# A change to a kernel

A Trainium2 kernel in raw Bass. Each change is traced through the code before it is run; then its result is given, and at the end why.

## The inputs

From the reference program:

~~~python
kernel_name = 'mk_conv_seq_d2_conv_nchw256_8379a1'
_drawn_inputs = setup_inputs
def setup_inputs(seed: int = 0):
    np.random.seed(seed)
    _w = jnp.asarray
    def _rec_inputs():
        import jax
        import jax.numpy as jnp
        _gk = jax.random.key(seed)
        x = -0.0002928 + 1 * jax.random.normal(jax.random.fold_in(_gk, 1), (4, 256, 64, 64), jnp.float32)
        return x
    x = _rec_inputs()
    def _L0_conv_setup():
        import jax, jax.numpy as jnp
        import numpy as np
        from jax import lax
        B, C, H, W = (4, 256, 64, 64)
        DN = ('NCHW', 'OIHW', 'NCHW')
        key = jax.random.key(seed)
        k1, k2, k3, k4, k5 = jax.random.split(key, 5)
        x = jax.random.normal(k1, (B, C, H, W), dtype=jnp.float32)
        w1 = jax.random.normal(k2, (128, C, 7, 7), dtype=jnp.float32) * 0.02
        b1 = jax.random.normal(k3, (128,), dtype=jnp.float32) * 0.02
        w2 = jax.random.normal(k4, (49, 128, 1, 1), dtype=jnp.float32) * 0.02
        b2 = jax.random.normal(k5, (49,), dtype=jnp.float32) * 0.02
        return {'x': x, 'w1': w1, 'b1': b1, 'w2': w2, 'b2': b2}
    _L0_conv_all = _L0_conv_setup()
    _L0_conv_in = {k: v for k, v in _L0_conv_all.items() if k in ('w1', 'b1', 'w2', 'b2', )}
    del _L0_conv_all
    def _L1_conv_setup():
        import jax, jax.numpy as jnp
        import numpy as np
        LN_EPS = 1e-05
        key = jax.random.key(seed)
        k0, k1, k2, k3, k4 = jax.random.split(key, 5)
        B_, F_, H_, T_ = (8, 256, 64, 512)
        S = 32
        x = jax.random.normal(k0, (B_, F_, H_, T_), dtype=jnp.float32)
        A = 0.1 * jax.random.normal(k1, (S, S), dtype=jnp.float32)
        Bvec = 0.1 * jax.random.normal(k2, (S,), dtype=jnp.float32)
        Cmat = 0.1 * jax.random.normal(k3, (S, F_), dtype=jnp.float32)
        D = 0.1 * jax.random.normal(k4, (F_,), dtype=jnp.float32)
        ln_w = jnp.ones((F_,), dtype=jnp.float32)
        ln_b = jnp.zeros((F_,), dtype=jnp.float32)
        return {'x': x, 'A': A, 'Bvec': Bvec, 'Cmat': Cmat, 'D': D, 'ln_w': ln_w, 'ln_b': ln_b}
    _L1_conv_all = _L1_conv_setup()
    _L1_conv_in = {k: v for k, v in _L1_conv_all.items() if k in ('A', 'Bvec', 'Cmat', 'D', 'ln_w', 'ln_b', )}
    del _L1_conv_all
    return {
        "x": x,
        "L0_conv_w1": _L0_conv_in["w1"],
        "L0_conv_b1": _L0_conv_in["b1"],
        "L0_conv_w2": _L0_conv_in["w2"],
        "L0_conv_b2": _L0_conv_in["b2"],
        "L1_conv_A": _L1_conv_in["A"],
        "L1_conv_Bvec": _L1_conv_in["Bvec"],
        "L1_conv_Cmat": _L1_conv_in["Cmat"],
        "L1_conv_D": _L1_conv_in["D"],
        "L1_conv_ln_w": _L1_conv_in["ln_w"],
        "L1_conv_ln_b": _L1_conv_in["ln_b"],
    }
def setup_inputs(seed=0):
    import zlib
    import numpy as np
    out = dict(_drawn_inputs(seed))
    spreads = {'L1_conv_ln_w': (1.0, 0.2), 'L1_conv_ln_b': (0.0, 0.1)}
    factors = {'L0_conv_b1': 8.0, 'L0_conv_b2': 3.067}
    for name, (base, spread) in spreads.items():
        noise = np.random.default_rng([zlib.crc32(name.encode()), seed]).standard_normal(out[name].shape)
        drawn = base * np.exp(spread * noise) if base else spread * noise
        out[name] = jnp.asarray(drawn.astype(out[name].dtype))
    for name, factor in factors.items():
        out[name] = (out[name] * factor).astype(out[name].dtype)
    return out
~~~

## The kernel

This version passes the check below. Parts that the changes do not touch are left out, as marked.

~~~python
from contextlib import ExitStack
import concourse.bass as bass
from concourse import mybir
F32 = mybir.dt.float32
F16 = mybir.dt.float16
U32 = mybir.dt.uint32
ALU = mybir.AluOpType
ACT = mybir.ActivationFunctionType
AX = mybir.AxisListType.X
ABSMAX = bass.bass_isa.ReduceOp.absmax
P = 128
BATCH, CH, HEIGHT, WIDTH = 4, 256, 64, 64
HALVES = CH // P
# ... lines 14 to 18 left out
ROWS, COLS = HEIGHT // 2, WIDTH // 2
# ... lines 20 to 23 left out
TILES = 2 * (ROWS // 4)
TROWS, TCOLS = 8, 16
XROWS, XTILES = ROWS // TROWS, COLS // TCOLS
STAGES = XROWS * XTILES
BROWS = TROWS + 2 * PAD
BCOLS = TCOLS + PAD
BANK = 512
LO = 64
# ... lines 32 to 34 left out
SEL_AT = K7 * TCOLS + TCOLS - 1
SEL_STEP = SEL_AT + (K7 - 1) * TCOLS + K7
SEL_WIDTH = (len(SEL_TAPS) - 1) * SEL_STEP + 2 * SEL_AT + (K7 - 1) * TCOLS + K7
SEL_DONE = 2 * len(SEL_TAPS) + 1
SPREAD = tuple(((c, None), (c + 1, None)) for c in range(0, TCOLS, 2))
# ... lines 40 to 43 left out
WIN = ROWS // 4
# ... lines 45 to 66 left out
SETS = 13
# ... lines 68 to 70 left out
STREAMS = {"A0": (0, 32, 0), "A1": (64, 96, 0), "A2": (0, 32, 1), "B0": (32, 64, 0), "B1": (32, 48, 1)}
# ... lines 72 to 77 left out
TILE = 32
# ... lines 79 to 94 left out
def conv_seq_kernel(nc, x, w1, b1, w2, b2, A, Bvec, Cmat, D, ln_w, ln_b, out):
    with ExitStack() as ctx:
        def sb(name, shape, dt=F32):
            return ctx.enter_context(nc.sbuf_tensor(name, shape, dt))
        def sem(name):
            return ctx.enter_context(nc.semaphore(name))
        xv = x.rearrange("b (h p) (r e) w -> b e h p r w", p=P, e=2)
        ov = out.rearrange("b (h p) (r e) w -> b e h p r w", p=P, e=2)
        id32 = sb("id32", [P, P])
        id16 = sb("id16", [P, P], F16)
        sel = sb("sel", [P, SEL_WIDTH], F16)
        ones = sb("ones", [P, P])
        eps = sb("eps", [P, 1])
        mask = sb("mask", [P, 1])
        W = sb("W", [P, SETS, BLOCK_STEPS, 2 * REL], F16)
        bias = sb("bias", [P, 1])
        winv = sb("winv", [P, 1])
        yc = sb("yc", [P, HALVES, WIDTH])
        dcol = sb("dcol", [P, HALVES])
        lnw = sb("lnw", [P, HALVES])
        lnb = sb("lnb", [P, HALVES])
        raw0 = sb("raw0", [P, HALVES, PROWS, WIDTH])
        R = [sb(f"R{i}", [P, BUFFER_WINS[i], HALVES, WIDTH]) for i in range(6)]
        V = [sb(f"V{i}", [P, 2, 2, WIN + 1, HALVES, COLS], F16) for i in range(RING)]
        Z = sb("Z", [P, 2, WIN, 4, COLS])
        ev = sb("ev", [P, BANK])
        amx = sb("amx", [P, 2, HALVES])
        aall = sb("aall", [P, 2, HALVES])
        sc = sb("sc", [P, 2, 8])
        with ExitStack() as early:
            def tmp(name, shape, dt=F32):
                return early.enter_context(nc.sbuf_tensor(name, shape, dt))
            def ptmp(name, shape):
                return early.enter_context(nc.psum_tensor(name, shape, F32))
# ... lines 129 to 136 left out
            b2row = tmp("b2row", [1, TAPS])
            gmax = tmp("gmax", [P, HALVES * GROUPS])
            tops = tmp("tops", [P, HALVES + 1])
            mrow = tmp("mrow", [HALVES + 1, 1])
            mdiag = tmp("mdiag", [HALVES + 1, HALVES + 1])
            wsc = tmp("wsc", [P, 10])
            powA = tmp("powA", [STATE, 2, 2, STATE])
            states = tmp("states", [STATE, WIDTH])
            cm = tmp("cm", [STATE, CH])
            pst = ptmp("pst", [P, 2, BANK])
# ... lines 147 to 153 stand in the diff
        xs = sb("xs", [P, HALVES * TROWS * 2 * TCOLS])
        band = sb("band", [P, 2, 2 * XROWS, BROWS, 2 * BCOLS], F16)
        tg = sb("tg", [P, HALVES, 16, WIDTH])
        o = sb("o", [P, 2, HALVES, 16, WIDTH])
        chs = sb("chs", [P, 2 * BANK])
        ds = sb("ds", [P, HALVES])
        E = chs[:, 0:16 * TAPS].rearrange("p (i k) -> p i k", k=TAPS)
        raw = (raw0, raw1)
# ... lines 162 to 167 stand in the diff
        wk = ctx.enter_context(nc.psum_tensor("wk", [P, 2, BANK], F32))
        ms16 = ms[:].bitcast(F16)
        cv16 = cv[:].bitcast(F16)
        last_banks = [wk[:, 0, :], wk[:, 1, :]] + [cv[:, i, :] for i in range(4)]
        spread_out = lambda m, s: spread_bank(m, s)[:, 0:2 * XROWS * BROWS * 4].rearrange(
            "p (n e c) -> p n e c", e=2, c=2)
        edge_out = lambda m, s: spread_bank(m, s)[:, 0:2 * XROWS * BROWS * len(SPREAD[s])].rearrange(
            "p (n c) -> p n c", c=len(SPREAD[s]))
        def band_step(low, s):
            rows = band[:, low].rearrange("p n r x -> p (n r) x")
            if s < TCOLS // 2:
                return rows.rearrange("p n (y z) -> p n y z", z=2)[:, :, s:s + 12:11, :]
            first = TCOLS if s == TCOLS // 2 else TCOLS + len(SPREAD[s - 1])
            return rows[:, :, first:first + len(SPREAD[s])]
        sum_of_step = lambda m, s: (spread_out if s < TCOLS // 2 else edge_out)(m, s)
        spread_bank = lambda m, r: last_banks[r % 6] if m == LAST else wk[:, r % 2, :]
        apply_bank = lambda m, y: last_banks[(0, 1, 4, 5, 2, 3, 0, 1)[y]] if m == LAST else wk[:, y % 2, :]
# ... lines 185 to 196 left out
        w_high, w_low = sem("w_high"), sem("w_low")
# ... lines 198 to 201 left out
        xs_in = [sem("tile_rows_in_0"), sem("tile_rows_in_1"), sem("tile_rows_in_2")]
# ... lines 203 to 210 left out
        y_done, xs_made, t_made = sem("y_done"), sem("xs_made"), sem("t_made")
# ... lines 212 to 215 left out
        ln_done, rstd, normed, affine = sem("ln_done"), sem("rstd"), sem("normed"), sem("affine_done")
        o_free = sem("out_dma")
# ... lines 218 to 222 left out
        xt_done, xt_high, xt_low = sem("x_turned"), sem("x_turned_high"), sem("x_turned_low")
# ... lines 224 to 236 left out
        def v_array(n, a, low):
            return slot(n, a)[:, low, :, 0:ARRAY_WINS[a]].rearrange("p w t h c -> p w t (h c)")
        def v_flat(n, a, low):
            return slot(n, a)[:, low, :, 0:ARRAY_WINS[a]].rearrange("p w t h c -> p w (t h c)")
# ... lines 241 to 245 left out
        def comp_row(h, row):
            i = next(i for i, rows in enumerate(COMP_GROUPS) if row in rows)
# ... lines 248 to 250 left out
        GN = P * K7
        products = lambda h, i: (unused[:, 4096:4096 + GROUPS * GN], w1raw[:, 0, 0:GROUPS * GN])[h][:, i * GN:i * GN + GN]
        quarter = lambda t, i, h: t[:, i // 2, h, 8 * (i % 2):8 * (i % 2) + 8, :].rearrange("p r w -> p (r w)")
        square_of = lambda i, h: R[i][:].rearrange("p t h w -> p (t h w)")[:, h * BANK:(h + 1) * BANK]
        applied_scale = lambda n: 6 + n // 2 % 2
        column = lambda a: a.rearrange("(p o) -> p o", o=1)
        block = ctx.enter_context(nc.Block())
        @block.sync
        def _(sp):
# ... lines 260 to 273 stand in the diff
                             w1.rearrange("m (h c) a b -> h m (c a b)", h=HALVES)[h]).then_inc(s_w1[h], 16)
                sp.dma_start(raw0[:, h, PAD:PAD + ROWS, :], xv[0, 0, h]).then_inc(first_in[h], 16)
            sp.wait_ge(s_comp, HALVES * GROUPS)
            sp.wait_ge(s_gmax, HALVES * GROUPS)
            for g in range(3):
                for h in range(HALVES):
# ... lines 280 to 290 stand in the diff
                    sp.dma_start(ov[BATCH - 1, 1, h, :, 8 * i:8 * i + 8, :],
                                 o[:, i // 2, h, 8 * (i % 2):8 * (i % 2) + 8, :]).then_inc(o_free, 16)
            sp.wait_ge(o_free, 64 * UNITS + 16 * HALVES * QUARTERS)
        @block.gpsimd
        def _(pool):
            def amax(n, par):
                pool.wait_ge(amax_part, 2 * n + 2)
                nc.gpsimd.partition_all_reduce(aall[:, par, :], amx[:, par, :], P, ABSMAX).then_inc(amax_all, 1)
            def difference(buffer, par, j):
# ... lines 300 to 339 left out
            def border(rows):
                for r in (0, PAD + ROWS):
                    nc.gpsimd.memset(rows[:, :, r:r + PAD, :], 0.0).then_inc(s_border, 1)
            def constants():
                for n, t in enumerate((id32, id16)):
# ... lines 345 to 351 left out
            def selections():
                nc.gpsimd.memset(sel[:, :], 0.0).then_inc(s_sel, 1)
                for n, base in enumerate((0, -LO)):
                    pool.wait_ge(s_sel, len(SEL_TAPS) * n + 1)
                    for s, (v0, v1) in enumerate(SEL_TAPS):
                        at = s * SEL_STEP + SEL_AT
                        v = sel[:, at:at + K7 * TCOLS].rearrange("p (u c) -> p u c", u=K7)[:, :, v0:v1]
# ... lines 359 to 394 left out
        def _(pe):
            def startup_read():
                pe.wait_ge(s_wcp, HALVES * ROW_COPIES)
                pe.wait_ge(s_u, HALVES * ROW_SUMS)
            def conv(n, first, last, cold=False):
                for d in range(first, last):
                    b, s = d // DSTEPS, 2 * (d % DSTEPS)
                    if d % DSTEPS == 0:
                        pe.wait_ge(vlo, ARRAYS * n + BLOCK_ARRAYS[b])
                        if cold:
                            pe.wait_ge(w_low, 2 * BLOCK_PARTS[b])
                        if cold and b == 0:
# ... lines 407 to 416 left out
                    for g, t, kind, later in ROUNDS:
                        total, a, ws, t0 = BLOCKS[b][g]
                        k0, k1, low = STREAMS[kind]
# ... lines 420 to 422 left out
                        to = cv[TILE * t:TILE * t + k1 - k0, bank_of(n)[total], :]
                        ins = pe.matmul(to.rearrange("p (w t c) -> p w t c", w=2, c=COLS)[:, :, :, c0:c1],
                                        W[:, ws, h * K7 + v, k0:k1],
                                        slot(n, a)[:, low, :, t0:t0 + WIN, h, c0 + v - PAD:c1 + v - PAD],
                                        skip_group_check=True, tile_position=(0, TILE * t),
                                        start=(b == SUM_FIRST[total] and s == 0 and (g, t) not in begun),
                                        stop=(b == SUM_LAST[total] and s == BLOCK_STEPS - 2 and not left[g, t]))
                        begun.add((g, t))
                    if d % DSTEPS == DSTEPS - 1:
                        ins.then_inc(conv_done, 1)
            ROUNDS_LEFT = {(g, t): sum(1 for r in ROUNDS if r[:2] == (g, t)) for g in (X, Y) for t in range(4)}
# ... lines 434 to 440 stand in the diff
                    ins = pe.transpose(wk[:, t // 4, (t % 4) * P:(t % 4 + 1) * P],
                                       Z[:, w, t].rearrange("p k c -> p (k c)"), id32[:, :])
                ins.then_inc(lt_ready, 1)
            def turn_attention(m, g):
                pe.wait_ge(soft, SOFT * m + SOFT)
                pe.wait_ge(normed, 4 * m + 4)
                for t in range(4):
                    for w in range(2):
                        c = w * 4 * P + t * P
                        ins = pe.transpose(ms16[:, g, c:c + P], HL[:, w * WIN + 4 * g + t, :], id16[:, :])
                ins.then_inc(ht_ready, 1)
            def spread(m, r):
# ... lines 453 to 457 left out
                for k, (c, edge) in enumerate(SPREAD[r]):
                    v = 3 - c if c < PAD else c - 6 if c > TCOLS - PAD - 1 else 0
                    for row in range(BROWS):
                        f = v * SEL_STEP + (BROWS - 1 - row) * TCOLS + BCOLS - 1 - c
                        last = row + TROWS * (XROWS - 1) + 1
                        if edge is None:
                            to = sum_of_step(m, r).rearrange("p (w j r) e c -> p w j r e c", w=2, j=XROWS)[:, :, :, row, :, k]
                            attention = AT[:, :, row:last:TROWS, c:c + TCOLS + 1:TCOLS]
                        else:
                            to = sum_of_step(m, r).rearrange("p (w j r) c -> p w j r c", w=2, j=XROWS)[:, :, :, row, k]
                            attention = AT[:, :, row:last:TROWS, c + TCOLS * edge]
                        ins = pe.matmul(to, sel[:, f:f + P], attention, start=True, stop=True)
                ins.then_inc(sel_done, 1)
            def apply(m, y):
# ... lines 472 to 477 stand in the diff
                    pe.wait_ge(xs_made, 8 * m + y - 1)
                begin = True
                out_rows = apply_bank(m, y).rearrange("p (r c) -> p r c", c=COLS)
                last = (XROWS // 2 if q == 0 else XROWS - 1, XTILES - 1)
                for j in range(XROWS):
                    r0, r1 = max(TROWS * j - PAD, 16 * q), min(TROWS * j + TROWS + PAD, 16 * q + 16)
                    if r0 >= r1:
                        continue
# ... lines 486 to 492 stand in the diff
                            begin = False
                ins.then_inc(y_done, 1)
            def sums_of_columns():
                for e in range(2):
                    ins = pe.matmul(ms[LO * e:LO * e + LO, 0, :], ones[:, 0:LO], chs[:, e * BANK:(e + 1) * BANK],
                                    tile_position=(0, LO * e), skip_group_check=True, start=True, stop=True)
                return ins
            def mean(m, q):
                pe.wait_ge(os_made, 2 * m + q + 1)
                if q:
                    pe.wait_ge(normed, 4 * m + 6)
                sums_of_columns().then_inc(mean_done, 1)
            def variance(m, q):
# ... lines 506 to 526 stand in the diff
                if m:
                    variance(m - 1, 1)
                turn_logits(m, 0)
                conv(n, 3, 5)
                turn_logits(m, 1)
                conv(n, 5, 19)
                turn_attention(m, 0)
                turn_attention(m, 1)
                conv(n, 19, 21)
# ... lines 536 to 548 left out
                spread(m, 9)
                conv(n, 27, 30)
                apply(m, 0)
                apply(m, 1)
                apply(m, 2)
                apply(m, 3)
                apply(m, 4)
                apply(m, 5)
                conv(n, 30, 33)
# ... lines 558 to 576 stand in the diff
                pe.matmul(pst[0:STATE, 0, 0:n], powA[:, j % 2, 1, :], states[:, 0:n], start=True, stop=True)
                pe.matmul(pst[0:STATE, 0, 64:96], powA[:, j % 2, 1, :], powA[:, j % 2, 0, :], start=True, stop=True)
                pe.matmul(pst[0:STATE, 0, 128:160], powA[:, j % 2, 0, :], powA[:, j % 2, 1, :],
                          start=True, stop=True).then_inc(s_pow, 1)
            def product(g):
                h, i = g // GROUPS, g % GROUPS
                if i == 0:
                    pe.wait_ge(s_w2s, 4)
                    pe.wait_ge(s_w1[h], 16)
                w1h = w1raw[:, h, :].rearrange("m (c t) -> m c t", t=TAPS)
                for a in range(CHUNKS):
                    if g:
                        pe.wait_ge(s_pcopy, CHUNKS * (g - 1) + a + 1)
                    for e, u in enumerate(COMP_GROUPS[i]):
                        ins = pe.matmul(pprod[LO * e:LO * e + LO, a, 0:LO * K7].rearrange("p (c v) -> p c v", v=K7),
                                        w2t[:, :], w1h[:, LO * a:LO * a + LO, u * K7:u * K7 + K7],
                                        tile_position=(0, LO * e), skip_group_check=True, start=True, stop=True)
                    ins.then_inc(s_prod, 1)
            def composite(g):
# ... lines 596 to 601 left out
                for v in range(K7):
                    last = pe.transpose(pcomp[:, g % 2, v * P:v * P + k],
                                        products(h, i)[0:k, :].rearrange("p (c v) -> p v c", v=K7)[:, v, :],
                                        id32[0:k, 0:k])
                last.then_inc(s_comp, 1)
            def turn_w2():
                pe.wait_ge(s_ident, 2)
                pe.wait_ge(s_w2, 16)
                pe.transpose(pst[:, 1, 0:TAPS], w2raw[:, :], id32[0:TAPS, 0:TAPS]).then_inc(s_w2t, 1)
            def turn_a():
                pe.wait_ge(s_scan_in, 48)
                pe.transpose(pst[0:STATE, 0, 0:STATE], powA[:, 0, 0, :], id32[0:STATE, 0:STATE]).then_inc(s_at, 1)
            def turn_maxima():
                pe.wait_ge(amax_part, 2)
                pe.wait_ge(s_gmax, HALVES * GROUPS + 1)
                pe.transpose(pst[0:HALVES + 1, 1, XM:XM + P], tops[:, :], id32[:, :]).then_inc(s_xturn, 1)
# ... lines 618 to 628 left out
            def scan_outputs():
                pe.wait_ge(s_powc, 3 * SCAN_STEPS + 1)
                for h in range(HALVES):
                    last = pe.matmul(pst[:, 0, h * WIDTH:(h + 1) * WIDTH], cm[:, h * P:(h + 1) * P], states[:, :],
                                     start=True, stop=True)
                last.then_inc(s_yc, 1)
# ... lines 635 to 659 left out
            product(6)
            composite(5)
            product(7)
            composite(6)
            composite(7)
            keep_warm(0)
            turn_maxima()
            spread_maxima()
            scan_outputs()
# ... lines 669 to 688 stand in the diff
            pe.wait_ge(late_cleared, 3)
            for n in range(1, UNITS):
                unit(n, n % 2)
            m = UNITS - 1
            variance(m - 1, 1)
# ... lines 694 to 700 stand in the diff
                                       Z[:, w, t].rearrange("p k c -> p (k c)"), id32[:, :])
                ins.then_inc(lt_ready, 1)
            def keep_running(w):
                if w == 0:
                    pe.wait_ge(l_soft, 2)
                if w == 3:
                    pe.wait_ge(normed, 4 * m + 4)
                bank = ms[:, 0, :] if w == 3 else wk[:, 0, :]
                for _ in range(IDLE_MATMULS[w]):
                    pe.matmul(bank[:, 0:5 * 2 * REL], id16[:, :], W[:, 0, 0:5, :].rearrange("p s k -> p (s k)"),
                              start=True, stop=True)
            def last_attention(w):
                pe.wait_ge(l_soft, (16, 20)[w])
                for t in range(WIN):
                    ins = pe.transpose(cv16[:, 2 + w, t * P:(t + 1) * P], HL[:, w * WIN + t, :], id16[:, :])
                ins.then_inc(ht_ready, 1)
# ... lines 717 to 731 left out
            def last_mean_half(i, h):
                pe.wait_ge(l_res, 6 + 2 * h)
                ins = pe.matmul(mean_bank(i), ones[:, :], quarter(o, i, h), start=(h == 0), stop=(h == 1),
                                skip_group_check=True)
                if h:
                    ins.then_inc(q_mean, 1)
            def last_variance(i):
# ... lines 739 to 746 left out
                for k, part in enumerate(parts):
                    ins = pe.matmul(var_bank(i), ones[:, :], part, start=(k == 0), stop=(k == len(parts) - 1))
                ins.then_inc(q_var, 1)
# ... lines 750 to 763 left out
        def _(act):
            def v_high(n, par, a, cold=False):
                if not (cold and a < RING):
# ... lines 767 to 770 left out
                nc.scalar.activation(v_array(n, a, 0), array(a), ACT.Identity, scale=sc[:, par, 3:4]).then_inc(vhi, 1)
            def sum_copy(n, par, s, dst, steps):
# ... lines 773 to 779 left out
                nc.scalar.activation(dst, summed(n, s), ACT.Identity, bias=add, scale=sc[:, par, 5:6]).then_inc(z_evac, 1)
# ... lines 781 to 786 left out
            def bound(n, par, h):
                act.wait_ge(raw_in[par], 16 * n + (16 if par else 0))
                if n == 1:
                    act.wait_ge(w_low, 2 * SETS)
                if h:
                    act.wait_ge(amax_part, 2 * n + 1)
                elif n >= 2:
                    act.wait_ge(ss_made, 2 * (n - 2))
                nc.scalar.activation(tg[:].rearrange("p h r w -> p (h r w)"),
                                     raw[par][:, h, PAD:PAD + ROWS, :].rearrange("p r w -> p (r w)"), ACT.Abs,
                                     accum_out=amx[:, par, h:h + 1]).then_inc(amax_part, 1)
            def fetch_rows(n, g):
# ... lines 799 to 812 stand in the diff
                for i in range(first, last):
                    nc.scalar.activation(E[:, i, :], E[:, i, :], ACT.Exp, bias=st[:, 1, i:i + 1],
                                         accum_out=st[:, 2, i:i + 1]).then_inc(exp_done, 1)
            def attention_high(m):
                act.wait_ge(soft, SOFT * m + 10)
                nc.scalar.copy(HL[:, :, 0:TAPS], E[:, :, :]).then_inc(hl_hi, 1)
            def turned_attention(m, g):
                act.wait_ge(ht_ready, 2 * m + g + 1)
# ... lines 821 to 826 stand in the diff
                q, h, w = y // 4, y // 2 % 2, y % 2
                if y == 0:
                    act.wait_ge(o_free, 64 * m + 64)
                act.wait_ge(y_done, 8 * m + y + 1)
                nc.scalar.activation(o[:, q, h, :, w:WIDTH:2], wk[:, y % 2, :].rearrange("p (r c) -> p r c", c=COLS),
                                     ACT.Identity, scale=sc[:, par, applied_scale(m):applied_scale(m) + 1]
                                     ).then_inc(xs_made, 1)
            def gelu(m, q, h):
                act.wait_ge(t_made, 4 * m + 2 * q + h + 1)
# ... lines 836 to 856 left out
            SPREAD = ((ms[0:LO, 1, :], ms[LO:P, 0, :]), (ms[LO:P, 1, :], ms[LO:P, 0, :]), (ms[LO:P, 0, :], ms[0:LO, 0, :]))
# ... lines 858 to 863 left out
            def scale_shift(m, q, h):
                act.wait_ge(normed, 4 * m + 2 * q + h + 5)
                nc.scalar.activation(o[:, q, h], o[:, q, h], ACT.Identity, bias=lnb[:, h:h + 1],
                                     scale=lnw[:, h:h + 1]).then_inc(affine, 1)
            def unit(n, par, nxt=True):
# ... lines 869 to 902 left out
                fetch_rows(n, 0)
                fetch_rows(n, 1)
                fetch_rows(n, 2)
# ... lines 906 to 910 left out
                if nxt:
                    v_high(n + 1, other, 0)
                attended(m, other, 3)
                gelu(m, 0, 0)
                gelu(m, 0, 1)
                attended(m, other, 4)
                attended(m, other, 5)
                gelu(m, 1, 0)
                attended(m, other, 6)
# ... lines 920 to 948 stand in the diff
                    act.wait_ge(amax_part, 2)
                    act.wait_ge(s_wscale, 11)
                    act.wait_ge(s_comp, GROUPS)
                for s in PART_ORDER[first:last]:
                    src, scale, step = weight_source(s)
                    if step:
                        act.wait_ge(s_u, step)
                    else:
                        act.wait_ge(s_wcp, HALVES * ROW_COPIES)
# ... lines 958 to 968 left out
            for dst, src in ((lnw, ln_w), (lnb, ln_b)):
                for h in range(HALVES):
                    act.dma_start(dst[:, h:h + 1], column(src[h * P:(h + 1) * P])).then_inc(o_free, 16)
# ... lines 972 to 1041 left out
            product_bound(6)
            first_bound(1)
            product_bound(7)
            weights_high(0, 1)
            v_high(0, 0, 0, cold=True)
            weights_high(1, 2)
            v_high(0, 0, 1, cold=True)
            v_high(0, 0, 2, cold=True)
            weights_high(2, 4)
            v_high(0, 0, 3, cold=True)
# ... lines 1052 to 1085 stand in the diff
            for n in range(1, UNITS - 1):
                unit(n, n % 2)
            unit(7, 1, nxt=False)
            m = UNITS - 1
            def last_exponentials(w):
                act.wait_ge(l_soft, 5 * w + 5)
                of = E[:, w * WIN:(w + 1) * WIN].rearrange("p i k -> p (i k)")
                nc.scalar.activation(of, of, ACT.Exp).then_inc(l_exp, 1)
            def last_high(w):
                act.wait_ge(l_soft, (14, 19)[w])
# ... lines 1096 to 1150 left out
        def _(dve):
# ... lines 1152 to 1216 left out
            def v_low(n, par, a):
                dve.wait_ge(vhi, ARRAYS * n + a + 1)
                dve.wait_ge(row_made, ROW_STEPS * n + ARRAY_READY[a])
                nc.vector.scalar_tensor_tensor(out=v_flat(n, a, 1), in0=array_flat(a), scalar=sc[:, par, 3:4],
                                               in1=v_flat(n, a, 0), op0=ALU.mult, op1=ALU.subtract).then_inc(vlo, 1)
            def scales(n, par):
                dve.wait_ge(amax_all, n + 1)
                s = lambda c, k=1: sc[:, par, c:c + k]
# ... lines 1225 to 1232 left out
                                        ALU.mult).then_inc(scale_steps, 1)
                dve.wait_ge(scale_steps, SCALES * n + 3)
                nc.vector.tensor_scalar(s(3), s(2), X_SCALE, None, ALU.mult).then_inc(scale_steps, 1)
                dve.wait_ge(scale_steps, SCALES * n + 5)
            def logit_scales(n, par):
                if not n:
                    dve.wait_ge(s_mask, 2)
                nc.vector.tensor_scalar(sc[:, par, 4:5], sc[:, par, 1:2], winv[:, :], 1 / X_SCALE, ALU.mult,
                                        ALU.mult).then_inc(scale_steps, 1)
# ... lines 1242 to 1251 stand in the diff
                dve.wait_ge(conv_done, NBLOCKS * n + SUM_LAST[s] + 1)
                dve.wait_ge(z_step, ZSTEPS * n + steps)
                nc.vector.scalar_tensor_tensor(out=out, in0=summed(n, s, p0, p1), scalar=sc[0:p1 - p0, par, scale:scale + 1],
                                               in1=other, op0=ALU.mult, op1=op).then_inc(z_step, 1)
            def fold_in(n, par, row, s, steps):
                add_sum(n, par, row, s, row, ALU.add, steps, p0=3 * TILE, p1=P)
            def combine(n, out, a, factor, b, op, steps):
                dve.wait_ge(z_step, ZSTEPS * n + steps)
                nc.vector.scalar_tensor_tensor(out=out, in0=a, scalar=factor, in1=b, op0=ALU.mult,
# ... lines 1261 to 1274 left out
            def logits_rows(n, first):
                if first:
# ... lines 1277 to 1289 left out
            def gather_taps(m, w):
# ... lines 1291 to 1294 left out
                a = wk[:].rearrange("p b (t e k) -> p (b t) k e", e=P // TA, k=TA)[:, :, :, 0:2]
                nc.vector.tensor_reduce(dst[:, :, 0:TA], a, AX, ALU.add).then_inc(soft, 1)
                b = wk[:].rearrange("p b (t e k) -> p (b t) k e", e=P // TB, k=TB)[:, :, :, 4:8]
# ... lines 1298 to 1321 left out
            def gelu_args(m, q, h, nxt=True):
                dve.wait_ge(xs_made, 8 * m + 4 * q + 2 * h + 2)
# ... lines 1324 to 1346 left out
            def unit(n, par, nxt=True):
# ... lines 1348 to 1400 left out
                    make_u2(n + 1, other)
                gelu_args(m, 0, 1)
                residual(m, 0, 0)
                residual(m, 0, 1)
                gelu_args(m, 1, 0)
                logits_2(n, par)
                residual(m, 1, 0)
                gelu_args(m, 1, 1)
                logits_rows(n, True)
# ... lines 1410 to 1436 stand in the diff
            def add_row(h, out, product, factor, other, op, after):
                if after:
                    dve.wait_ge(s_u, ROW_SUMS * h + after)
                flat3 = lambda a: a.rearrange("p (v k) -> p v k", v=K7)
                nc.vector.scalar_tensor_tensor(out=flat3(out), in0=product, scalar=factor, in1=flat3(other), op0=ALU.mult,
                                               op1=op).then_inc(s_u, 1)
            def row_sums(h, row):
                g, p = comp_row(h, row)
                u, w = lambda i: ut[:, i, h, :], lambda r: wc[:, r, h, :]
# ... lines 1446 to 1468 left out
            def maximum_rows():
# ... lines 1470 to 1472 left out
                nc.vector.tensor_scalar(mdiag[:, :], id32[0:HALVES + 1, 0:HALVES + 1], mrow[:, 0:1], None,
# ... lines 1474 to 1493 left out
            def weights_low(first, last):
                for n, s in enumerate(PART_ORDER[first:last], start=first):
# ... lines 1496 to 1498 left out
                    for at, k0, k1 in ((LO, 0, TA), (REL, TA, REL)):
                        nc.vector.scalar_tensor_tensor(out=part[:, :, at:at + k1 - k0], in0=src[:, :, k0:k1],
                                                       scalar=scale, in1=part[:, :, k0:k1], op0=ALU.mult,
                                                       op1=ALU.subtract).then_inc(w_low, 1)
# ... lines 1503 to 1550 left out
            weights_low(0, 1)
            v_low(0, 0, 1)
            weights_low(1, 2)
            relative_bias()
            make_x2_plus(0)
            weights_low(2, 4)
            v_low(0, 0, 2)
            v_low(0, 0, 3)
            make_x2_minus(0)
# ... lines 1560 to 1572 stand in the diff
            v_low(0, 0, 7)
            weights_low(8, 9)
            make_q2(0)
            logits_1(0, 0)
# ... lines 1577 to 1586 stand in the diff
            v_low(0, 0, 9)
            make_u0(1, 1)
            weights_low(12, 13)
            make_x1_plus(1)
            v_low(0, 0, 10)
            make_x1_minus(1)
            make_u2(1, 1)
# ... lines 1594 to 1609 stand in the diff
            for n in range(1, UNITS - 1):
                unit(n, n % 2)
            unit(7, 1, nxt=False)
            m = UNITS - 1
            logits_i(m, 1)
            logits_0(m, 1)
            def last_shift(w):
                dve.wait_ge(lt_ready, 2 * m + w + 1)
                if w == 0:
                    dve.wait_ge(var_done, 2 * m)
                turned = (wk[:], cv[:, 0:2, :])[w]
# ... lines 1621 to 1659 left out
            scale_of_last = sc[:, 1, applied_scale(m):applied_scale(m) + 1]
# ... lines 1661 to 1681 left out
            def last_args(y):
# ... lines 1683 to 1688 left out
                dve.wait_ge(y_done, 8 * m + y + 1)
# ... lines 1690 to 1694 left out
            def last_residual(y):
                q, h, w = y // 4, y // 2 % 2, y % 2
                if y == 0:
                    dve.wait_ge(o_free, 64 * m + 64)
# ... lines 1699 to 1744 left out
~~~

## The check

Each version is built for the chip and then run in the instruction-level simulator with its race detector on. The run must end, and the outputs must be finite and agree with the reference within bounds. A version can fail by a data race, a semaphore race, a deadlock, NaN or inf, wrong values, a read of memory that it has not written, or a refusal by the build. The simulator fills memory that was never written with NaN and refuses most reads of bytes that still belong to an earlier tile.

## Change 1, to the kernel above

~~~diff
--- before.py
+++ after.py
@@ -147,7 +147,7 @@
             pcomp = ptmp("pcomp", [P, 2, 2 * BANK])
             pprod = ptmp("pprod", [P, CHUNKS, BANK])
         raw1 = sb("raw1", [P, HALVES, PROWS, WIDTH])
-        XT = sb("XT", [P, 2, TILES, HALVES, P], F16)
+        XT = sb("XT", [P, STAGES, 2, 2, HALVES, P], F16)
         HL = sb("HL", [P, 16, P], F16)
         AT = sb("AT", [P, 2, ROWS + 2 * PAD, COLS], F16)
         st = sb("st", [P, 5, 16])
@@ -162,6 +162,9 @@
         stages = [AT[:, w, PAD:PAD + ROWS, :].rearrange("p r c -> p (r c)").bitcast(F32) for w in range(2)] + [xs[:, :]]
         tile_rows = lambda n, g, h: xv[n // 2, n % 2, h][:, TROWS * (g // XTILES):TROWS * (g // XTILES) + TROWS,
                                                          2 * TCOLS * (g % XTILES):2 * TCOLS * (g % XTILES) + 2 * TCOLS]
+        XS = band[:].rearrange("p l n r x -> p (l n r x)")[:, 0:STAGES * 4 * HALVES * P].rearrange(
+            "p (g l f) -> p g l f", g=STAGES, l=2)
+        columns_of = lambda k: stages[k % 3].rearrange("p (i c w) -> p w i c", c=TCOLS, w=2)
         stage = lambda k: stages[k % 3].rearrange("p (h r c) -> p h r c", h=HALVES, r=TROWS)
         ms = ctx.enter_context(nc.psum_tensor("ms", [P, 2, BANK], F32))
         cv = ctx.enter_context(nc.psum_tensor("cv", [P, 4, BANK], F32))
@@ -260,14 +263,18 @@
             def load(n, par, b):
                 for h in range(HALVES):
                     sp.dma_start(raw[par][:, h, PAD:PAD + ROWS, :], xv[b, par, h]).then_inc(raw_in[par], 16)
-            def store(n, par, b, q):
-                for h in range(HALVES):
-                    sp.wait_ge(affine, 4 * (n - 1) + 2 * q + h + 1)
-                    sp.dma_start(ov[b, 1 - par, h, :, 16 * q:16 * q + 16, :], o[:, q, h]).then_inc(o_free, 16)
+            def store(n, par, b, q, h):
+                sp.wait_ge(affine, 4 * (n - 1) + 2 * q + h + 1)
+                sp.dma_start(ov[b, 1 - par, h, :, 16 * q:16 * q + 16, :], o[:, q, h]).then_inc(o_free, 16)
             def next_load(n, par, b):
                 sp.wait_ge(pool_rows, POOL_ROWS * n)
-                sp.wait_ge(xt_done, 8 * n)
                 load(n + 1, 1 - par, b)
+            def turn_x(n, first, last):
+                for g in range(first, last):
+                    k = STAGES * n + g
+                    sp.wait_ge(xt_low, k + 1)
+                    sp.dma_start_transpose(XT[:, g].rearrange("p l w h c -> p (l w h) c"),
+                                           XS[:, g].rearrange("p l f -> p (l f)")).then_inc(xt_done, 16)
             sp.dma_start(w2raw[:, :], w2.rearrange("k m a b -> k (m a b)")).then_inc(s_w2, 16)
             for h in range(HALVES):
                 sp.dma_start(w1raw[:, h, :],
@@ -280,11 +287,17 @@
                     sp.dma_start(stage(g)[:, h], tile_rows(0, g, h)).then_inc(xs_in[g], 16)
             load(1, 1, 0)
             next_load(1, 1, 1)
+            turn_x(0, 0, STAGES)
             for n in range(1, UNITS):
-                store(n, n % 2, (n - 1) // 2, 0)
+                b = (n - 1) // 2
+                turn_x(n, 0, 4)
+                store(n, n % 2, b, 0, 0)
+                turn_x(n, 4, STAGES)
+                store(n, n % 2, b, 0, 1)
                 if n < UNITS - 2:
                     next_load(n + 1, (n + 1) % 2, (n + 2) // 2)
-                store(n, n % 2, (n - 1) // 2, 1)
+                store(n, n % 2, b, 1, 0)
+                store(n, n % 2, b, 1, 1)
             for i in range(QUARTERS):
                 for h in range(HALVES):
                     sp.wait_ge(q_done[h], i + 1)
@@ -434,7 +447,8 @@
             def turn_logits(m, w):
                 if w == 0:
                     pe.wait_ge(z_step, ZSTEPS * m + ZSTEPS)
-                    pe.wait_ge(xt_low, 8 * m + 8)
+                    if m:
+                        pe.wait_ge(xs_made, 8 * m)
                 else:
                     pe.wait_ge(soft, SOFT * m + 2)
                 for t in range(WIN):
@@ -472,6 +486,7 @@
                 q, h, w = y // 4, y // 2 % 2, y % 2
                 if y == 0:
                     pe.wait_ge(blo, 10 * m + 10)
+                    pe.wait_ge(xt_done, 16 * STAGES * (m + 1))
                 if m == LAST and y >= 6:
                     pe.wait_ge(l_res, y - 5)
                 if m < LAST and y >= 2:
@@ -486,7 +501,7 @@
                     for e in range(XTILES):
                         to = out_rows[:, r0 - 16 * q:r1 - 16 * q, (COLS - BCOLS) * e:(COLS - BCOLS) * e + BCOLS]
                         for k, (xl, bl) in enumerate(((0, 0), (1, 0), (0, 1))):
-                            ins = pe.matmul(to, XT[:, xl, 2 * (XTILES * j + e) + w, h, :],
+                            ins = pe.matmul(to, XT[:, XTILES * j + e, xl, w, h, :],
                                             band[:, bl, XROWS * w + j, r0 - TROWS * j + PAD:r1 - TROWS * j + PAD,
                                                  BCOLS * e:BCOLS * e + BCOLS],
                                             start=begin, stop=(k == 2 and (j, e) == last), skip_group_check=True)
@@ -506,21 +521,6 @@
                 pe.wait_ge(ss_made, 2 * m + q + 1)
                 pe.wait_ge(d_made, 4 * m + 2 * q + 2)
                 sums_of_columns().then_inc(var_done, 1)
-            def turn_x(n, par, g, cold=False):
-                if cold and g == 0:
-                    startup_read()
-                if g < 2 and not cold:
-                    pe.wait_ge(xs_made, 8 * n - 1 + g)
-                if g >= 2:
-                    pe.wait_ge(xt_low, 8 * n + g - 1)
-                k = STAGES * n + g
-                pe.wait_ge(xs_in[k % 3], 32 * (k // 3) + 32)
-                for w in range(2):
-                    for h in range(HALVES):
-                        c = (w * HALVES + h) * P
-                        rows = stage(k)[:, h].rearrange("p r c -> p (r c)")
-                        ins = pe.transpose(wk[:, g % 2, c:c + P], rows[:, w:2 * P:2], id32[:, :])
-                ins.then_inc(xt_done, 1)
             def unit(n, par):
                 m = n - 1
                 conv(n, 0, 3)
@@ -558,19 +558,11 @@
                 apply(m, 6)
                 apply(m, 7)
                 mean(m, 0)
-                turn_x(n, par, 0)
-                turn_x(n, par, 1)
                 conv(n, 33, 40)
-                turn_x(n, par, 2)
-                turn_x(n, par, 3)
                 variance(m, 0)
                 conv(n, 40, 45)
-                turn_x(n, par, 4)
                 mean(m, 1)
-                turn_x(n, par, 5)
                 conv(n, 45, 49)
-                turn_x(n, par, 6)
-                turn_x(n, par, 7)
             def scan_step(j):
                 n = 1 << j
                 pe.wait_ge(s_powc, 3 * j + 1)
@@ -669,20 +661,12 @@
             keep_warm(1)
             bias_products()
             conv(0, 0, 6, cold=True)
-            turn_x(0, 0, 0, cold=True)
             conv(0, 6, 10, cold=True)
-            turn_x(0, 0, 1, cold=True)
             conv(0, 10, 16, cold=True)
-            turn_x(0, 0, 2, cold=True)
             conv(0, 16, 26, cold=True)
-            turn_x(0, 0, 3, cold=True)
             conv(0, 26, 30, cold=True)
-            turn_x(0, 0, 4, cold=True)
-            turn_x(0, 0, 5, cold=True)
             conv(0, 30, 44, cold=True)
-            turn_x(0, 0, 6, cold=True)
             conv(0, 44, 46, cold=True)
-            turn_x(0, 0, 7, cold=True)
             conv(0, 46, 49, cold=True)
             pe.wait_ge(s_sel, SEL_DONE)
             pe.wait_ge(s_const, 2)
@@ -694,7 +678,8 @@
             def last_logits(w):
                 if w == 0:
                     pe.wait_ge(z_step, ZSTEPS * m + ZSTEPS)
-                    pe.wait_ge(xt_low, 8 * m + 8)
+                    if m:
+                        pe.wait_ge(xs_made, 8 * m)
                 to = (wk, cv)[w]
                 for t in range(WIN):
                     ins = pe.transpose(to[:, t // 4, (t % 4) * P:(t % 4 + 1) * P],
@@ -799,14 +784,15 @@
                 k = STAGES * n + g
                 if g < 3:
                     act.wait_ge(sel_done, STEPS * n)
-                    act.wait_ge(xt_done, STAGES * n)
-                else:
-                    act.wait_ge(xt_done, k - 2)
+                act.wait_ge(xt_low, k - 2)
                 for h in range(HALVES):
                     act.dma_start(stage(k)[:, h], tile_rows(n, g, h)).then_inc(xs_in[k % 3], 16)
-            def turned_x(n, par, g):
-                act.wait_ge(xt_done, 8 * n + g + 1)
-                nc.scalar.activation(XT[:, 0, 2 * g:2 * g + 2].rearrange("p t h c -> p (t h c)"), wk[:, g % 2, :],
+            def x_high(n, par, g):
+                k = STAGES * n + g
+                act.wait_ge(xs_in[k % 3], 32 * (k // 3) + 32)
+                if not g:
+                    act.wait_ge(y_done, 8 * n) if n else act.wait_ge(w_low, 2 * SETS)
+                nc.scalar.activation(XS[:, g, 0].rearrange("p (w i c) -> p w i c", w=2, c=TCOLS), columns_of(k),
                                      ACT.Identity, scale=sc[:, par, 3:4]).then_inc(xt_high, 1)
             def exponentials(m, first, last):
                 act.wait_ge(soft, SOFT * m + 7)
@@ -821,6 +807,8 @@
                 nc.scalar.copy(AT[:, :, PAD + 16 * g:PAD + 16 * g + 16, :].rearrange("p w r c -> p w (r c)"),
                                ms16[:, g, :].rearrange("p (w f) -> p w f", w=2)).then_inc(at_copy, 1)
             def band_high(m, r):
+                if not r:
+                    act.wait_ge(xt_done, 16 * STAGES * (m + 1))
                 act.wait_ge(sel_done, 10 * m + r + 1)
                 nc.scalar.copy(band_step(0, r), sum_of_step(m, r)).then_inc(bhi, 1)
             def attended(m, par, y):
@@ -920,29 +908,29 @@
                 attended(m, other, 7)
                 spread_mean(m, 0)
                 gelu(m, 1, 1)
-                turned_x(n, par, 0)
+                x_high(n, par, 0)
                 fetch_rows(n, 3)
                 square(m, 0, 0)
-                turned_x(n, par, 1)
+                x_high(n, par, 1)
                 fetch_rows(n, 4)
                 square(m, 0, 1)
-                turned_x(n, par, 2)
+                x_high(n, par, 2)
                 fetch_rows(n, 5)
                 inverse_deviation(m, 0)
-                turned_x(n, par, 3)
+                x_high(n, par, 3)
                 fetch_rows(n, 6)
                 if nxt:
                     v_high(n + 1, other, 1)
                 scale_shift(m, 0, 0)
-                turned_x(n, par, 4)
+                x_high(n, par, 4)
                 fetch_rows(n, 7)
                 spread_mean(m, 1)
                 table_of_ln()
-                turned_x(n, par, 5)
+                x_high(n, par, 5)
                 square(m, 1, 0)
                 square(m, 1, 1)
-                turned_x(n, par, 6)
-                turned_x(n, par, 7)
+                x_high(n, par, 6)
+                x_high(n, par, 7)
                 scale_shift(m, 0, 1)
             def weights_high(first, last):
                 if first == 0:
@@ -1052,34 +1040,34 @@
             weights_high(4, 8)
             v_high(0, 0, 4)
             v_high(0, 0, 5)
-            turned_x(0, 0, 0)
-            fetch_rows(0, 3)
             weights_high(8, 10)
             sum_1(0, 0)
-            turned_x(0, 0, 1)
-            fetch_rows(0, 4)
             v_high(0, 0, 6)
             v_high(0, 0, 7)
             v_high(0, 0, 8)
-            turned_x(0, 0, 2)
-            fetch_rows(0, 5)
             v_high(0, 0, 9)
             weights_high(10, 11)
-            turned_x(0, 0, 3)
-            fetch_rows(0, 6)
             sum_2(0, 0)
             weights_high(11, 12)
             v_high(0, 0, 10)
             weights_high(12, 13)
-            turned_x(0, 0, 4)
-            fetch_rows(0, 7)
-            turned_x(0, 0, 5)
             bound(1, 1, 0)
             bound(1, 1, 1)
             v_high(1, 1, 0)
             v_high(1, 1, 1)
-            turned_x(0, 0, 6)
-            turned_x(0, 0, 7)
+            x_high(0, 0, 0)
+            fetch_rows(0, 3)
+            x_high(0, 0, 1)
+            fetch_rows(0, 4)
+            x_high(0, 0, 2)
+            fetch_rows(0, 5)
+            x_high(0, 0, 3)
+            fetch_rows(0, 6)
+            x_high(0, 0, 4)
+            fetch_rows(0, 7)
+            x_high(0, 0, 5)
+            x_high(0, 0, 6)
+            x_high(0, 0, 7)
             act.wait_ge(late_cleared, 3)
             act.wait_ge(o_free, 64)
             act.preload_act_table_set("natural_log_exp_and_others")
@@ -1242,10 +1230,11 @@
                 dve.wait_ge(scale_steps, SCALES * n + 6)
                 nc.vector.tensor_scalar(sc[:, par, 5:6], sc[:, par, 4:5], mask[:, :], None,
                                         ALU.mult).then_inc(scale_steps, 1)
-            def turned_x_low(n, par, g):
-                dve.wait_ge(xt_high, 8 * n + g + 1)
-                low, high = (XT[:, l, 2 * g:2 * g + 2].rearrange("p t h c -> p (t h c)") for l in (1, 0))
-                nc.vector.scalar_tensor_tensor(out=low, in0=wk[:, g % 2, :], scalar=sc[:, par, 3:4], in1=high,
+            def x_low(n, par, g):
+                k = STAGES * n + g
+                dve.wait_ge(xt_high, k + 1)
+                low, high = (XS[:, g, l].rearrange("p (w i c) -> p w i c", w=2, c=TCOLS) for l in (1, 0))
+                nc.vector.scalar_tensor_tensor(out=low, in0=columns_of(k), scalar=sc[:, par, 3:4], in1=high,
                                                op0=ALU.mult, op1=ALU.subtract).then_inc(xt_low, 1)
             ev3 = ev[:, :].rearrange("p (i c) -> p i c", c=COLS)
             def add_sum(n, par, out, s, other, op, steps, p0=0, p1=P, scale=4):
@@ -1410,27 +1399,27 @@
                 centre(m, 0, 0)
                 residual(m, 1, 1)
                 centre(m, 0, 1)
-                turned_x_low(n, par, 0)
+                x_low(n, par, 0)
                 if nxt:
                     make_y1_plus(n + 1)
-                turned_x_low(n, par, 1)
+                x_low(n, par, 1)
                 logits_rows(n, False)
                 if nxt:
                     make_y1_minus(n + 1)
                 logits_d(n, par)
-                turned_x_low(n, par, 2)
+                x_low(n, par, 2)
                 normalise(m, 0, 0)
                 normalise(m, 0, 1)
-                turned_x_low(n, par, 3)
+                x_low(n, par, 3)
                 if nxt:
                     v_low(n + 1, other, 0)
                     v_low(n + 1, other, 1)
                 centre(m, 1, 0)
                 centre(m, 1, 1)
-                turned_x_low(n, par, 4)
-                turned_x_low(n, par, 5)
-                turned_x_low(n, par, 6)
-                turned_x_low(n, par, 7)
+                x_low(n, par, 4)
+                x_low(n, par, 5)
+                x_low(n, par, 6)
+                x_low(n, par, 7)
             def product_maxima():
                 dve.wait_ge(s_gmax, HALVES * GROUPS)
                 nc.vector.tensor_reduce(tops[:, HALVES:HALVES + 1], gmax[:, :], AX, ALU.max).then_inc(s_gmax, 1)
@@ -1560,13 +1549,11 @@
             weights_low(4, 5)
             v_low(0, 0, 4)
             weights_low(5, 6)
-            turned_x_low(0, 0, 0)
             make_y2_plus(0)
             v_low(0, 0, 5)
             logit_scales(0, 0)
             fold_1(0, 0)
             make_y2_minus(0)
-            turned_x_low(0, 0, 1)
             weights_low(6, 7)
             v_low(0, 0, 6)
             weights_low(7, 8)
@@ -1577,10 +1564,8 @@
             make_q3(0)
             weights_low(9, 10)
             v_low(0, 0, 8)
-            turned_x_low(0, 0, 2)
             weights_low(10, 11)
             make_q1(0)
-            turned_x_low(0, 0, 3)
             logits_2(0, 0)
             weights_low(11, 12)
             make_u1(1, 1)
@@ -1594,16 +1579,20 @@
             scales(1, 1)
             make_y1_plus(1)
             make_y1_minus(1)
-            turned_x_low(0, 0, 4)
             logits_rows(0, True)
-            turned_x_low(0, 0, 5)
             logits_rows(0, False)
             v_low(1, 1, 0)
             v_low(1, 1, 1)
             logits_d(0, 0)
-            turned_x_low(0, 0, 6)
             logit_scales(1, 1)
-            turned_x_low(0, 0, 7)
+            x_low(0, 0, 0)
+            x_low(0, 0, 1)
+            x_low(0, 0, 2)
+            x_low(0, 0, 3)
+            x_low(0, 0, 4)
+            x_low(0, 0, 5)
+            x_low(0, 0, 6)
+            x_low(0, 0, 7)
             dve.wait_ge(late_cleared, 3)
             dve.wait_ge(s_d_in, 32)
             dve.wait_ge(normed, 4)
~~~

### Trace

1. The hunks, in order.
   - XT is reshaped to `[P, STAGES, 2, 2, HALVES, P]`.
   - `XS` (a view of `band`) and `columns_of` are added.
   - SP: `store` is split by half, `next_load` loses its `xt_done` wait, and `turn_x` is a DMA transpose with `xt_done` += 16. The SP order is rewritten.
   - PE: `turn_logits` and `last_logits` wait on `xs_made` instead of `xt_low`. `apply` gains an `xt_done` wait and a new XT index. `turn_x` and its calls go.
   - ACT: `fetch_rows` waits on `xt_low, k - 2`. `turned_x` becomes `x_high` (stage to XS). `band_high` gains an `xt_done` wait. In `unit` the names change in place, and the startup calls move to the end.
   - DVE: `turned_x_low` becomes `x_low`. Its `unit` calls keep their places and its startup calls move to the end.

2. Sizes. STAGES is 4 * 2 = 8. Old XT is 2*16*2*128 = 8192 fp16, and new XT is 8*2*2*2*128 = 8192. With PAD 3 (K7 = 7), `band` is 2*8*14*38 = 8512 fp16 and XS takes 8*4*2*128 = 8192, so XS fits. Each `f` is 512. No SBUF growth.

3. Does the layout agree? A stage holds 2*8*32 = 512 fp32. `columns_of` splits it as i = (h r) = 16, c = 16, w = 2, and writes XS in order (w, h, r, c). Blocks of 128 are therefore (l w h), with position r*16 + c inside. Transposing [128, 1024] by blocks gives XT[position, (l w h), channel]. `apply` reads `XT[:, XTILES * j + e, xl, w, h, :]`, and the removed PE code took `rows[:, w:2 * P:2]`, the same positions. The layout agrees. The dtype is F16, the destination is SBUF and the issuer is SP, which is what the Trainium skill's DMA page asks of the hardware transpose.

4. `band` now has two tenants. x_high(n,0) waits `y_done, 8 * n`, so all eight applies of m = n-1 have read the band. x_low follows `xt_high`, and the DMA follows `xt_low`. band_high(m,0) waits `16 * STAGES * (m + 1)`, i.e. 128 for m = 0, so every transpose has landed before the band is rewritten. The steps write columns 0..15 and 22..37 for s < 8, and from 16 on for the edges; the full edge lengths are in left-out lines.

5. Could a shared `xt_done` be met by a later unit's early increments? Unit n's transposes need x_high(n,0), which needs y_done 8n, which comes after apply(m) and its `xt_done` wait. No later transpose is in flight, so the full total means all landed.

6. Waits that went with the removed PE block: `startup_read`, `xs_made`, `xt_low` and `xs_in`. `xs_in` moves into x_high, with 32*(k//3)+32. wk is no longer used for x; `xs_made, 8 * m` before turn_logits orders the ACT reads of wk by the earlier applies. At startup x_high(0,0) waits `w_low, 2 * SETS`, behind all weight work. Nothing visible is left open there.

7. Stage reuse. With the `sel_done` wait kept for g < 3, buffer k%3 is free once x_low(k-3) is done, which is `xt_low` = k-2. The bytes are safe, but the wait now makes ACT depend on DVE progress, where before it depended on PE. Does the in-order ACT stream still get through? For n = 1, m = 0, k = 8 + g:
   - fetch_rows(1,3) needs xt_low 9, from x_low(1,0). DVE reaches it after centre(0,0,1). ACT has already passed spread_mean(0,0) and gelu(0,1,1). This clears.
   - fetch_rows(1,4) needs 10 and fetch_rows(1,5) needs 11. x_low(1,2) comes before normalise(0,0,0), so inverse_deviation behind fetch 5 is not needed yet. This clears.
   - fetch_rows(1,6) needs 12, from x_low(1,3), after normalise(0,0,1). inverse_deviation(0,0) precedes it on ACT. This clears.
   - fetch_rows(1,7) needs k-2 = 13, from x_low(1,4), the thirteenth increment. It needs the next step.

8. The DVE order in `unit` is `x_low(n, par, 3)`, the v_low pair, `centre(m, 1, 0)`, `centre(m, 1, 1)`, `x_low(n, par, 4)`. The ACT order is `x_high(n, par, 4)`, `fetch_rows(n, 7)`, `spread_mean(m, 1)`. Does centre(0,1,*) need spread_mean(0,1)? The body of centre is left out, but the data decides much. `sums_of_columns` puts the sums of columns 0..511 only on partitions 0..63 of ms bank 0, and those of 512..1023 only on 64..127. ACT's `SPREAD` pairs copy `ms[LO:P, 0, :]` to both halves of bank 1 and `ms[0:LO, 0, :]` to the upper half of bank 0. Only then does every channel partition hold every mean. Centring half 1 on 128 partitions needs that spread, just as spread_mean(m,0) precedes half 0 on ACT.

9. So ACT holds at `act.wait_ge(xt_low, 13)` with spread_mean(0,1) behind it. DVE holds in centre(0,1,0) for that spread, with x_low(1,4), the thirteenth increment, behind it. Both sequencers are in order and neither can pass. Formerly the wait was `xt_done, k - 2` = 13, from PE's turn_x(1,4), which needed only `xt_low` 8+3 = 11, from x_low 2. That precedes the centres, so there was no cycle. Could v_low(n+1,other,1) be a hold as well? Its v_high(n+1,other,1) sits on ACT before fetch 7. No.

10. Remaining places. On SP, turn_x(1,0,4) needs xt_low 12, and the store then waits on affine 1 from scale_shift(0,0,0), which precedes fetch 7. It passes. turn_x(1,4,8) needs 13 and joins the stall. At startup, fetch_rows(0,7) needs xt_low 5; x_low(0,4) follows x_low(0,3) directly and needs only x_high(0,4), which ACT issues first. Startup finishes, so the cycle is met in unit 1.

11. Weighing. Layout, aliasing and semaphore totals hold on the printed lines. The cycle fetch_rows(1,7) → x_low(1,4) → centre(0,1,*) → spread_mean(0,1) → behind fetch_rows(1,7) holds on every schedule, resting only on centre needing the spread means. The forecast is a hang in unit 1, before any output can be compared.

Verdict before the run: it deadlocks (chance of passing: 9 in 100).

### Result

The version deadlocked.

~~~text
DeadlockException: Deadlock detected!
simulate(): machine quiescent with 5 timeline(s) still parked — deadlock:
  Core 0: ACT waits for DVE, DVE waits for ACT.
  Core 0: ACT is stuck at I-13352 (DMACopy, kernel.py:789): x_turned_low (Sem196) is 12 and must be >= 13. DVE I-15296 (TensorScalarPtr, kernel.py:1237) would add 1, but comes 4 instructions after I-15289, where DVE is stuck; 51 more instructions would add to it.
  Core 0: DVE is stuck at I-15289 (EventSemaphore, just before kernel.py:1330): mean_spread (Sem167) is 3 and must be >= 6. ACT I-13355 (TensorCopy, kernel.py:851) would add 1, but comes 2 instructions after I-13352, where ACT is stuck; 38 more instructions would add to it.
  Core 0: PL is stuck at I-428 (EventSemaphore, just before kernel.py:338): squared (Sem168) is 2 and must be >= 4. ACT I-13365 (Activation, kernel.py:830) would add 1, but comes 8 instructions after I-13352, where ACT is stuck; 25 more instructions would add to it.
  Core 0: PE is stuck at I-3331 (EventSemaphore, just before kernel.py:512): ss_made (Sem169) is 1 and must be >= 2. PL I-429 (TensorTensor, kernel.py:338) would add 1, but comes 1 instruction after I-428, where PL is stuck; 12 more instructions would add to it.
  Core 0: SP is stuck at I-97 (DmaTransposeAnt, kernel.py:276): x_turned_low (Sem196) is 12 and must be >= 13. DVE I-15296 (TensorScalarPtr, kernel.py:1237) would add 1, but comes 4 instructions after I-15289, where DVE is stuck; 51 more instructions would add to it.
~~~

## Trying a fix

Steps 7 to 9 found it: ACT's fetch_rows(1, 7) wants x_turned_low 13 and has 12, while DVE wants mean_spread 6 and has 3, with x_low(1, 4) behind. The fetch must follow spread_mean(m, 1); after square(m, 1, 1) the centres are also likely past.

~~~diff
--- before.py
+++ after.py
@@ -924,5 +924,4 @@
                 scale_shift(m, 0, 0)
                 x_high(n, par, 4)
-                fetch_rows(n, 7)
                 spread_mean(m, 1)
                 table_of_ln()
@@ -930,4 +929,5 @@
                 square(m, 1, 0)
                 square(m, 1, 1)
+                fetch_rows(n, 7)
                 x_high(n, par, 6)
                 x_high(n, par, 7)
~~~

The mean copies now precede the fetch, so DVE can centre half 1 and run x_low(n, par, 4), whose count the fetch needs. x_high(n, par, 5) and x_high(n, par, 6) use rows fetched earlier; only x_high(n, par, 7) needs the moved fetch. No count changes. The risk is a fault that the hang hid: the transposed layout, the reuse of band, or an unordered reuse of AT as a stage. None shows in the printed lines. Chance of passing: 77 in 100.

The patched version passed the check.

The run confirms that the wait cycle is gone with no other fault in the check; the patched version was not run on a chip. The patch cures the fault and keeps the whole change. "The fetch must follow `spread_mean(m, 1)`" is too strong: `x_low(n, par, 4)` ahead of the centres breaks the cycle too. That the fetch may also stand after the squares rests on left-out bodies, and the pass bears it out.

## Why change 1 failed

An in-order queue may not wait for a count whose producer stands, on its own queue, behind work that needs something later on the waiting queue. The rule comes from code and message; the Trainium skill's PSUM page calls the ScalarE and VectorE queues strict FIFO. Before the change, `act.wait_ge(xt_done, k - 2)` was met by PE's `turn_x`, whose needs did not include the second half's centres. A chip would hang on the same waits (not run).

The trace in hindsight. The forecast of a hang was right, and steps 7 to 9 decided it. Step 9 says the old path "needed only `xt_low` 8+3 = 11"; `turn_x(1,4)` also waited on `xs_in[0]` at 32*4+32 = 160 and stood behind `variance(m, 0)`. Its 11 is right, and neither extra needs `centre(0,1)`.

Step 8 inferred from the data flow that `centre` needs `spread_mean`, its body being left out. The message shows DVE held for `mean_spread` four instructions ahead of the thirteenth increment, and the patched version, in which that spread no longer stands behind the fetch, passes; together they bear the inference out. Step 10's statement that SP joins at 13 is confirmed by I-97. The layout of step 3 and the band aliasing of steps 4 and 5 could not be judged by the hang; the patched version's pass bears them out.

To carry over. When a prefetch wait moves from one engine's semaphore to another's, find the instruction that gives the exact increment waited for, and check that neither it nor anything ahead of it on its queue needs, directly or through another queue, work behind the new wait.
